# A change to a kernel

A Trainium2 kernel in raw Bass. Each change is traced through the code before it is run; then its result is given, and at the end why.

## The inputs

From the reference program:

~~~python
kernel_name = 'mk_flamingo_gated_d2_seqx_r8_75bba5'
~~~

The reference program's inputs, by name, type and shape:

~~~text
x: float32 [4, 256, 256]
ctx_1024: float32 [4, 256, 128]
fside_BxSx2_0: float32 [4, 256, 2]
g_xattn: float32 [2]
g_ffn: float32 [2]
L0_xattn_in_proj_w: float32 [256, 128]
L0_xattn_conv_w: float32 [256, 4]
L0_xattn_conv_b: float32 [256]
L0_xattn_x_proj_w: float32 [40, 256]
L0_xattn_dt_proj_w: float32 [256, 8]
L0_xattn_dt_proj_b: float32 [256]
L0_xattn_A_log: float32 [256, 16]
L0_xattn_D: float32 [256]
L0_ffn_Wg: float32 [8, 256, 256]
L0_ffn_Wu: float32 [8, 256, 256]
L0_ffn_Wd: float32 [8, 256, 256]
L0_ffn_Wr: float32 [256, 8]
L0_ffn_temperature: float32 [1]
L1_xattn_Wq: float32 [256, 256]
L1_xattn_Wkv: float32 [128, 512]
L1_xattn_Wout: float32 [256, 256]
L1_xattn_bout: float32 [256]
L1_ffn_gate_w: float32 [256, 8]
L1_ffn_gate_b: float32 [8]
L1_ffn_w1: float32 [8, 256, 1024]
L1_ffn_b1: float32 [8, 1024]
L1_ffn_w2: float32 [8, 1024, 256]
L1_ffn_b2: float32 [8, 256]
~~~

## The kernel

This version passes the check below. Parts that the changes do not touch are left out, as marked.

~~~python
from contextlib import ExitStack
import numpy as np
import concourse.bass as bass
from concourse import mybir
ALU = mybir.AluOpType
ACT = mybir.ActivationFunctionType
F32 = mybir.dt.float32
BF16 = mybir.dt.bfloat16
F32R = mybir.dt.float32r
AX = mybir.AxisListType
P = 128
BATCH, SEQ, DM = 4, 256, 256
NT = BATCH * SEQ // P
TOK = BATCH * SEQ
CTX = 128
DI, DS, DC, DR = 256, 16, 4, 8
EXPERTS = 8
F0, F1 = 256, 1024
HEADS, HD = 32, 8
EPS = 1e-5
GOLDEN = 1.0 / np.e
LOWER, UPPER = 0.5 - np.log(4.0 / 3.0), 0.5
FAR = 1e36
SLOT_TILES = 2 * TOK // P + EXPERTS - 1
TWO_PI = 2.0 * np.pi
ARENA = 34208
TABLES = ARENA - 4352
SLOT_WORDS = 2 * 32 * 256 // 2
ROUND = 1.5 * 2.0 ** 23
def constants():
    ident = np.eye(P, dtype=np.float32)
    rows = np.tile(np.eye(32, dtype=np.float32), (3, 1))
    before = np.zeros((P, EXPERTS, EXPERTS), np.float32)
# ... lines 34 to 42 left out
    numbers = np.concatenate([np.tile(np.arange(P, dtype=np.float32), (P, 1)), part, part + 2 * TOK + P,
                              np.tile(np.float32(code), (P, 1)), np.tile(np.float32(tile), (P, 1))], axis=1)
    return {"ident": ident, "rows": rows, "before": before, "freq": freq, "lower": lower, "numbers": numbers}
def program(nc, a, out, upto=99):
    ctx = ExitStack()
    with ctx:
        def sb(name, shape, dt=F32):
            return ctx.enter_context(nc.sbuf_tensor(name, shape, dt))
        def sem(name):
            return ctx.enter_context(nc.semaphore(name))
        ps = ctx.enter_context(nc.psum_tensor("ps", [P, 8, 512], F32))
        X = sb("X", [P, NT, DM])
# ... lines 55 to 58 left out
        before = sb("before", [P, EXPERTS, EXPERTS])
# ... lines 60 to 72 left out
        with (nc.sbuf_tensor("gu_r", [P, 2, 2, 2, 2, F0], F32R) as gu_r,
              nc.sbuf_tensor("xr", [P, 2, 2, TOK], F32R) as xr):
# ... lines 75 to 77 left out
            def __init__(self, start=0, memory=None):
                self.used = start
                self.memory = arena if memory is None else memory
# ... lines 81 to 105 left out
        set_up = sem("set_up")
        stored = sem("stored")
        dve_order = sem("dve_order")
        act_order = sem("act_order")
        L = {n: sem("ln_" + n) for n in ["stat", "agg", "var", "rstd", "xn", "xnT_ps", "xnT"]}
        def ln_dve(dve, n, early=False):
            ln_stats(dve, n, early)
            ln_scale(dve, n)
        def ln_tile_stats(dve, tiles):
            for t in tiles:
                nc.vector.bn_stats(stats[:, t, :], X[:, t, :]).then_inc(L["stat"], 1)
        def ln_stats(dve, n, early=False):
            if not early:
                ln_tile_stats(dve, range(NT))
            for t in range(NT):
                dve.wait_ge(L["stat"], NT * n + t + 1)
                nc.vector.bn_aggr(meanvar[:, t, :], stats[:, t, :]).then_inc(L["agg"], 1)
            dve.wait_ge(L["agg"], NT * n + NT)
            nc.vector.tensor_scalar(vareps[:, :], meanvar[:, :, 1], EPS, None, ALU.add).then_inc(L["var"], 1)
        def ln_scale(dve, n):
            dve.wait_ge(L["rstd"], n + 1)
            for t in range(NT):
                nc.vector.tensor_scalar(xn[:, t, :], X[:, t, :], meanvar[:, t, 0:1], rstd[:, t:t + 1],
                                        ALU.subtract, ALU.mult).then_inc(L["xn"], 1)
        def ln_pool(pool, n):
            pool.wait_ge(L["var"], n + 1)
            nc.gpsimd.tensor_tensor(rstd[:, :], vareps[:, :], minushalf[:, :], ALU.pow).then_inc(L["rstd"], 1)
        def ln_pe(pe, n):
            for th in range(2):
                pe.wait_ge(L["xn"], NT * n + 4 * th + 4)
                for c in range(2):
                    for q in range(4):
                        mm = nc.tensor.transpose(ps[:, 2 * th + c, q * P:(q + 1) * P],
                                                 xn[:, 4 * th + q, c * P:(c + 1) * P], ident[:, :])
                    mm.then_inc(L["xnT_ps"], 1)
        def ln_act(act, n):
            for th in range(2):
                for c in range(2):
                    act.wait_ge(L["xnT_ps"], 4 * (n - 1) + 2 * th + c + 1)
                    nc.scalar.copy(xnT[:, c, th * 512:(th + 1) * 512], ps[:, 2 * th + c, :]).then_inc(L["xnT"], 1)
# ... lines 146 to 181 left out
        S = {n: sem("ssm_" + n) for n in names}
# ... lines 183 to 311 left out
            def spread(bank, row, done):
                for th in range(2):
                    mm = nc.tensor.matmul(ps[:, bank + th, :], rows_bf[:, row, :], bc3[:, th * 512:(th + 1) * 512],
                                          start=True, stop=True)
                mm.then_inc(done, 1)
            def add_y(e):
                for th in range(2):
                    mm = nc.tensor.matmul(ps[:, 4 + 2 * e + th, :], ident[:, :], hC[:, e, th * 512:(th + 1) * 512],
                                          start=False, stop=False, skip_group_check=True)
                mm.then_inc(S["Y"], 1)
# ... lines 322 to 331 left out
            def step(n, more=True):
                if more:
                    pe.wait_ge(S["dBu"], 2 * n + 2)
                    spread(0, n + 1, S["B"])
                pe.wait_ge(S["hC"], 2 * n + 1)
                add_y(0)
                pe.wait_ge(S["hC"], 2 * n + 2)
                if more:
                    spread(2, DS + n + 1, S["C"])
                add_y(1)
# ... lines 342 to 401 left out
        SSM_LOADS = 8
# ... lines 403 to 409 left out
        def link(ins):
            step_count[0] += 1
            ins.then_inc(dve_order, 1)
            return step_count[0]
        def then(dve, ins):
            dve.wait_ge(dve_order, link(ins))
# ... lines 416 to 430 left out
        def by_tile(row):
            return per_tile[:, row, :].unsqueeze(2).to_broadcast([P, NT, EXPERTS])
# ... lines 433 to 439 left out
        M = {n: sem("moe0_" + n) for n in ["d0", "d1", "w_hi", "w_lo", "x_hi", "x_lo", "router", "lg", "tanh", "dist",
                    "exp", "w0", "w1", "gu", "silu", "h", "dn", "acc", "ready"]}
        def gate0_pe(pe):
            pe.wait_ge(L["xnT"], 4)
            pe.wait_ge(M["router"], 16)
            for t in range(NT):
                for c in range(2):
                    mm = nc.tensor.matmul(ps[:, 7, t * EXPERTS:(t + 1) * EXPERTS], xnT[:, c, t * P:(t + 1) * P],
                                          router0[:, c, :], start=(c == 0), stop=(c == 1))
            mm.then_inc(M["lg"], 1)
        def gate0_act(act):
            th, dist, w, fb = (golden[:, k, :, :] for k in range(4))
            split_x_act(act)
            high_act(act, 0, 32)
            act.wait_ge(M["ready"], 1)
            act.wait_ge(M["lg"], 1)
            lg = ps[:, 7, 0:NT * EXPERTS].rearrange("p (t e) -> p t e", t=NT)
# ... lines 457 to 460 left out
        def gate0_dve(dve):
# ... lines 462 to 464 left out
            then(dve, v.reciprocal(temp[:, :], temp[:, :]))
            v.tensor_scalar(halfrt[:, :], temp[:, :], 0.5, None, ALU.mult).then_inc(M["ready"], 1)
            for t in range(NT):
                link(v.tensor_copy(before_all[:, t, :], before[:, :, :].rearrange("p e j -> p (e j)")))
# ... lines 469 to 495 left out
        def split_x_act(act):
            for c in range(2):
                act.wait_ge(L["xnT"], 3 + c)
                nc.scalar.copy(xr[:, 0, c, :], xnT[:, c, :]).then_inc(M["x_hi"], 1)
        def split_x_dve(dve):
            for c in range(2):
                dve.wait_ge(M["x_hi"], c + 1)
                nc.vector.tensor_tensor(xr[:, 1, c, :], xnT[:, c, :], xr[:, 0, c, :].bitcast(F32), ALU.subtract
                                        ).then_inc(M["x_lo"], 1)
        def high_act(act, slot, landed):
            act.wait_ge(M[f"w{slot}"], landed)
            nc.scalar.copy(gu_r[:, slot, 0, :, :, :].rearrange("p g c n -> p (g c n)"),
                           gu_w[:, slot, :, :, :].rearrange("p g c n -> p (g c n)")).then_inc(M["w_hi"], 1)
        def low_dve(dve, slot, e):
            dve.wait_ge(M["w_hi"], e + 1)
            nc.vector.tensor_tensor(gu_r[:, slot, 1, :, :, :].rearrange("p g c n -> p (g c n)"),
                                    gu_w[:, slot, :, :, :].rearrange("p g c n -> p (g c n)"),
                                    gu_r[:, slot, 0, :, :, :].rearrange("p g c n -> p (g c n)").bitcast(F32),
                                    ALU.subtract).then_inc(M["w_lo"], 1)
        def moe0_sp(sp):
            def load_up(e, slot):
                one = bass.ds(e, 1)
                for k, n in enumerate(["L0_ffn_Wg", "L0_ffn_Wu"]):
                    sp.dma_start(gu_w[:, slot, k, :, :], a[n][one, :, :].rearrange("o (k p) f -> p (o k) f", p=P)
                                 ).then_inc(M[f"w{slot}"], 16)
            def load_down(e, slot):
                one = bass.ds(e, 1)
                sp.dma_start(d_w[:, slot, :, :], a["L0_ffn_Wd"][one, :, :].rearrange("o (k p) f -> p (o k) f", p=P)
                             ).then_inc(M[f"d{slot}"], 16)
# ... lines 525 to 535 left out
        def moe0_pe(pe):
# ... lines 537 to 549 left out
            def down(k, q, w_wait):
# ... lines 551 to 553 left out
                pe.wait_ge(M["h"], 2 * k + 4)
                pe.wait_ge(M["acc"], 4 * k + 4)
                for t in range(4):
                    for f in range(2):
# ... lines 558 to 561 left out
            def turn(i, last):
                for q in range(4):
                    if not (last and q == 3):
                        up(4 * i + q + 1, (q + 1) % 4, 2 * i + (q + 1) // 2 + 1)
                    down(4 * i + q, q, 16 * i + 16)
# ... lines 567 to 588 left out
        def moe0_dve(dve):
            def hidden(k, q):
                for f in range(2):
                    dve.wait_ge(M["silu"], 2 * k + f + 1)
                    dve.wait_ge(M["dn"], k + 1)
                    nc.vector.tensor_tensor(h0[:, q % 2, f, :], silu[:, f, :], ps[:, 2 * f + 1, :],
                                            ALU.mult).then_inc(M["h"], 1)
            def add(i, q):
                th = q % 2
                dve.wait_ge(M["dn"], 4 * i + q + 3)
                dve.wait_ge(M["acc"], 8 + 16 * i + 4 * q - 4)
                for t in range(4):
                    tile = 4 * th + t
                    nc.vector.scalar_tensor_tensor(X[:, tile, :], ps[:, 4 + 2 * th + t // 2, (t % 2) * 256:(t % 2) * 256 + 256],
                                                   comb[:, tile, bass.ds(2 * i + q // 2, 1)], X[:, tile, :],
                                                   ALU.mult, ALU.add).then_inc(M["acc"], 1)
            def turn(i, last):
                for q in range(4):
# ... lines 607 to 613 left out
                    if last and q >= 2:
                        dve.wait_ge(M["acc"], 8 + 8 * EXPERTS - 4 * (3 - q))
                        ln_tile_stats(dve, range(4 * (q - 2), 4 * (q - 2) + 4))
            dve.sem_inc(M["h"], 2)
            dve.sem_inc(M["acc"], 8)
            hidden(0, 0)
            with dve.Fori(0, EXPERTS // 2 - 1) as i:
                turn(i, False)
            turn(EXPERTS // 2 - 1, True)
            dve.wait_ge(M["acc"], 8 + 8 * EXPERTS)
        r1 = Region()
        qk1 = r1("qk1", [P, 2, HEADS, SEQ], BF16)
# ... lines 626 to 643 left out
        parts_d = nc.dram_tensor("parts_d", [2, 3, DM, TOK], BF16, kind="Internal").ap()
        max_d = nc.dram_tensor("max_d", [BATCH, 3, HEADS, SEQ], BF16, kind="Internal").ap()
        GROUPS = HEADS // 4
        T = {n: sem("att_" + n) for n in ["unit0", "unit1", "ang", "red", "sin", "w", "sw", "proj", "rope", "part",
# ... lines 648 to 650 left out
        def att_sp_weights(sp):
            sp.dma_start(wq[:, :, :], a["L1_xattn_Wq"].rearrange("(k p) n -> p k n", p=P)).then_inc(T["w"], 16)
            sp.dma_start(wkv[:, :], a["L1_xattn_Wkv"]).then_inc(T["w"], 16)
            sp.dma_start(wout[:, :, :], a["L1_xattn_Wout"].rearrange("(k p) n -> p k n", p=P)).then_inc(T["w"], 16)
        def store_parts(sp, un):
            dst = parts_d[1 - un // 2, :, (un % 2) * P:(un % 2 + 1) * P, :].rearrange("i p t -> p i t")
            sp.dma_start(dst, parts[un % 2]).then_inc(T[f"sent{un % 2}"], 16)
        def load_rows(sp, b, k, unit=None):
            heads = slice(0, HEADS) if unit is None else slice(unit * HEADS // 2, (unit + 1) * HEADS // 2)
            done = T[f"qk{b % 3}"] if unit is None else T[f"unit{unit}"]
            for i in range(3):
                for j in range(3):
                    r = (3 * i + j) * HD
                    src = parts_d[k, j if k else i, heads.start * HD:heads.stop * HD, b * SEQ:(b + 1) * SEQ]
                    sp.dma_start(qk_rows[b % 3][r:r + HD, k, heads, :], src.rearrange("(h d) t -> d h t", d=HD)
                                 ).then_inc(done, 16)
        def ones_of(sp, slot):
            sp.dma_start(ka[slot][72:75, :, :], minus_one[:, :].unsqueeze(1).to_broadcast([3, HEADS, SEQ])
                         ).then_inc(T[f"qk{slot}"], 16)
        def keys_sp(sp):
            sp.dma_start(bout[:, :], a["L1_xattn_bout"].unsqueeze(0)).then_inc(T["bout"], 16)
            sp.wait_ge(T["part"], 6)
            for un in range(2):
                store_parts(sp, un)
            sp.wait_ge(T["blank"], 1)
            ones_of(sp, 0)
            sp.wait_ge(T["sent0"], 16)
            sp.wait_ge(T["sent1"], 16)
            load_rows(sp, 0, 1)
        def att_sp(sp):
# ... lines 681 to 685 left out
            def put_max(b):
                sp.wait_ge(T["mrow"], b + 1)
                sp.dma_start(max_d[b].rearrange("i h t -> h i t"), m_parts).then_inc(T["msent"], 16)
                sp.wait_ge(T["msent"], 16 * (b + 1))
                sp.dma_start(qa[b % 3][72:75, :, :], max_d[b]).then_inc(T["mput"], 16)
# ... lines 691 to 707 left out
            for e in range(2):
                load_expert(sp, e)
            put_max(3)
        def angles_pe(pe):
            pe.wait_ge(ld_pos, 16)
            for th in range(2):
                mm = nc.tensor.matmul(ps[:, th, :], freq[:, :], posT[:, th * 512:(th + 1) * 512], start=True, stop=True)
            mm.then_inc(T["ang"], 1)
# ... lines 716 to 731 left out
        def angles_copy_act(act):
            act.wait_ge(T["ang"], 1)
            nc.scalar.copy(sin[:, :], ps[:, 0:2, :].rearrange("p a b -> p (a b)")).then_inc(T["red"], 1)
        def angles_abs_act(act):
            act.wait_ge(T["red"], 7)
            nc.scalar.activation(cos[:, :], sin[:, :], ACT.Abs).then_inc(T["sin"], 1)
        def angles_sin_act(act):
            nc.scalar.activation(sin[:, :], sin[:, :], ACT.Sin).then_inc(T["sin"], 1)
            act.wait_ge(T["red"], 8)
            nc.scalar.activation(cos[:, :], cos[:, :], ACT.Sin).then_inc(T["sin"], 1)
        def kv_act(act):
            for k in range(6):
                act.wait_ge(T["kv"], k + 1)
                dst = raw[:, k // 2, k % 2, :] if k < 4 else vv[:, 4 * (k - 4):4 * (k - 4) + 4, :].rearrange("p a b -> p (a b)")
                nc.scalar.copy(dst, ps[:, 4 + 2 * (k % 2):6 + 2 * (k % 2), :].rearrange("p a b -> p (a b)")
                               ).then_inc(T["raw"], 1)
# ... lines 748 to 771 left out
        def blank_rows(pool, slot):
            nc.gpsimd.memset(qk_rows[slot][64:P, :, :, :].rearrange("p a b c -> p (a b c)").bitcast(F32), 0.0
                             ).then_inc(T["blank"], 1)
            pool.wait_ge(T["blank"], slot + 1)
# ... lines 776 to 797 left out
        def att_pe(pe):
# ... lines 799 to 808 left out
            def A(b, hd, par, n):
                pe.wait_ge(T["max"], n + 1)
                for qt in range(2):
                    mm = nc.tensor.matmul(ps[:, par, qt * 256:(qt + 1) * 256],
                                          one(qa[b % 3][:, :, qt * P:(qt + 1) * P], hd),
                                          one(ka[b % 3][:, :, :], hd), start=True, stop=True)
                mm.then_inc(T["A"], 1)
            def B(b, hd, pair, n, js=(0, 1)):
                if js[0] == 0:
                    pe.wait_ge(T["exp"], n + 1)
                for j in js:
                    for kc in range(2):
                        mm = nc.tensor.matmul(ps[:, 2 + 2 * pair + j, kc * 256:(kc + 1) * 256],
                                              one(ka[b % 3][:, :, kc * P:(kc + 1) * P], hd + j),
                                              one(qa[b % 3][:, :, :], hd + j), start=True, stop=True)
                if js[-1] == 1:
                    mm.then_inc(T["B"], 1)
# ... lines 826 to 836 left out
            def max_rows(b):
                pe.wait_ge(T["max"], HEADS * (b + 1) + 2)
                for qt in range(2):
                    mm = nc.tensor.transpose(ps[0:32, 7, qt * P:(qt + 1) * P], mx[:, b % 2, qt, :], ident[:, :])
                mm.then_inc(T["mT"], 1)
            def turn(b, i, ahead, at, last):
                for s in range(2):
                    G = 8 * b + 2 * i + s
# ... lines 845 to 911 left out
        def one(view, hd):
            if isinstance(hd, int):
                return view[:, hd, :]
            return view[:, bass.ds(hd, 1), :].rearrange("r o n -> r (o n)")
# ... lines 916 to 918 left out
            def exps(s, G):
                for p in range(2):
                    act.wait_ge(T["B"], 2 * G + p + 1)
                    act.wait_ge(T["pv"], G + 1)
                    nc.scalar.activation(probs[:, 2 * s + p, :, :, :].rearrange("p a b c -> p (a b c)"),
                                         ps[:, 2 + 2 * p:4 + 2 * p, :].rearrange("p a b -> p (a b)"), ACT.Exp,
                                         scale=float(1.0 / np.sqrt(np.float32(HD)))).then_inc(T["exp"], 1)
            def evac(g, G):
                act.wait_ge(T["pv"], G + 1 + 2)
                nc.scalar.copy(o_rows[:, bass.ds(g, 1), :].rearrange("p a b -> p (a b)"), ps[:, 6, 0:256]
                               ).then_inc(T["o"], 1)
            def turn(b, i, last):
                for s in range(2):
                    if not (last and s == 1):
                        exps((s + 1) % 2, 8 * b + 2 * i + s + 1)
                    evac(2 * i + s, 8 * b + 2 * i + s)
# ... lines 935 to 940 left out
                turn(b, GROUPS // 2 - 1, True)
            for k in range(4):
                act.wait_ge(T["aT_ps"], k + 1)
                th, c = k // 2, k % 2
                nc.scalar.copy(attnT[:, c, th * 512:(th + 1) * 512], ps[:, k, :]).then_inc(T["aT"], 1)
        def att_dve(dve):
            v = nc.vector
            dve.wait_ge(T["sin"], 3)
            dve.wait_ge(T["part"], 6)
            for un in range(2, 4):
                base = 4 * (un % 2)
                pr = parts[un % 2]
                dve.wait_ge(T["proj"], 2 * un - 3)
                v.tensor_tensor(
                    rope_a, ps[:, base:base + 2, :].rearrange("p a b -> p (a b)"), cos[:, :], ALU.mult).then_inc(T["rope"], 1)
                dve.wait_ge(T["proj"], 2 * un - 2)
                v.tensor_tensor(rope_b, ps[:, base + 2:base + 4, :].rearrange("p a b -> p (a b)"), sin[:, :],
                                ALU.mult).then_inc(T["rope"], 1)
                dve.wait_ge(T["rope"], 2 * un - 2)
                then(dve, v.tensor_tensor(rope_a, rope_a, rope_b, ALU.add))
                dve.wait_ge(T[f"sent{un % 2}"], 16)
                v.tensor_copy(pr[:, 0, :], rope_a).then_inc(T["part"], 1)
                dve.wait_ge(T["part"], 3 * un + 1)
                then(dve, v.tensor_tensor(rope_b, rope_a, pr[:, 0, :], ALU.subtract))
                v.tensor_copy(pr[:, 1, :], rope_b).then_inc(T["part"], 1)
                dve.wait_ge(T["part"], 3 * un + 2)
                v.tensor_tensor(pr[:, 2, :], rope_b, pr[:, 1, :], ALU.subtract).then_inc(T["part"], 1)
                dve.wait_ge(T["part"], 3 * un + 3)
            dve.sem_inc(T["max"], 2)
            def head_max(slot, hd, par, n):
                dve.wait_ge(T["A"], n + 1)
                at = slice(hd, hd + 1) if isinstance(hd, int) else bass.ds(hd, 1)
                v.tensor_reduce(mx[:, slot, :, at].rearrange("p a o -> p (a o)"),
                                ps[:, par, :].rearrange("p (a k) -> p a k", a=2), AX.X, ALU.max).then_inc(T["max"], 1)
            def max_split(b):
                dve.wait_ge(T["mT"], b + 1)
                if b:
                    dve.wait_ge(T["msent"], 16 * b)
                then(dve, v.tensor_copy(m_rest[:, 0, :], ps[0:32, 7, 0:256]))
                then(dve, v.tensor_copy(m_parts[:, 0, :], m_rest[:, 0, :]))
                then(dve, v.tensor_tensor(m_rest[:, 1, :], m_rest[:, 0, :], m_parts[:, 0, :], ALU.subtract))
                then(dve, v.tensor_copy(m_parts[:, 1, :], m_rest[:, 1, :]))
                v.tensor_tensor(m_parts[:, 2, :], m_rest[:, 1, :], m_parts[:, 1, :], ALU.subtract).then_inc(T["mrow"], 1)
            with dve.Fori(0, HEADS // 2) as i:
                for j in range(2):
                    head_max(0, 2 * i + j, j, 2 * i + j)
            max_split(0)
            for hd in range(8):
                head_max(1, hd, hd % 2, HEADS + hd)
            for b in range(BATCH):
                if b + 1 < BATCH:
                    with dve.Fori(4, HEADS // 2) as i:
                        for j in range(2):
                            head_max((b + 1) % 2, 2 * i + j, j, HEADS * (b + 1) + 2 * i + j)
                    max_split(b + 1)
                if b + 2 < BATCH:
                    for hd in range(8):
                        head_max(b % 2, hd, hd % 2, HEADS * (b + 2) + hd)
                for gg in range(GROUPS // 2):
                    dve.wait_ge(T["oT"], 4 * b + gg + 1)
                    o = ps[:, 7, :].rearrange("p (m c) -> p m c", c=32)
                    then(dve, v.reciprocal(recip16, o[:, :, HD:HD + 1]))
                    for qt in range(2):
                        dst = attn[:, 2 * b + qt, 64 * gg:64 * gg + 64].rearrange("p (m c) -> p m c", c=HD)
                        ins = v.tensor_tensor(dst, o[:, 8 * qt:8 * qt + 8, 0:HD],
                                              recip16[:, 8 * qt:8 * qt + 8, :].to_broadcast([P, 8, HD]), ALU.mult)
                        if qt == 0:
                            link(ins)
                    ins.then_inc(T["attn"], 1)
            for t in range(NT):
                dve.wait_ge(T["out"], t // 2 + 1)
                o = ps[:, 4 + (t // 2) % 2 + 2 * (t // 4), (t % 2) * 256:(t % 2) * 256 + 256]
                v.scalar_tensor_tensor(X[:, t, :], o, tg[:, 1:2], X[:, t, :], ALU.mult, ALU.add).then_inc(T["X3"], 1)
                if t % 2:
                    dve.wait_ge(T["X3"], t + 1)
                    ln_tile_stats(dve, range(t - 1, t + 1))
        def att_pool(pool):
            g = nc.gpsimd
            g.memset(v_pad.rearrange("p a b c d -> p (a b c d)"), 0.0).then_inc(T["setv"], 1)
            pool.wait_ge(T["setv"], 1)
            g.memset(v_pad[:, :, :, :, HD:HD + 1].rearrange("p a b c d -> p (a b c) d"), 1.0).then_inc(T["setv"], 1)
            pool.wait_ge(T["setv"], 2)
            pool.wait_ge(T["raw"], 6)
            for b in range(BATCH):
                with pool.Fori(0, GROUPS // 2) as i:
                    for s in range(2):
                        pool.wait_ge(T["pv"], 8 * b + 2 * i + s + 1)
                        src = vv[:, 2 * b:2 * b + 2, bass.ds(32 * (2 * i + s), 32)]
                        for kc in range(2):
                            ins = g.tensor_copy(v_pad[:, s, kc, :, 0:HD], src[:, kc, :].rearrange("p (h d) -> p h d", d=HD))
                            if kc == 0:
                                ins.then_inc(T["setv"], 1)
                        ins.then_inc(T["vpad"], 1)
        r2 = Region()
        w_sb = r2("w_sb", [P, EXPERTS, 2, 2 * F1])
        r2 = Region(0, arena_high)
        router1 = r2("router1", [P, 2, EXPERTS])
        gate_b = r2("gate_b", [1, EXPERTS])
        b2_sb = r2("b2_sb", [EXPERTS, DM])
        b1_rows = r2("b1_rows", [EXPERTS * F1 // P, P])
        b1_sb = r2("b1_sb", [P, EXPERTS, F1 // P])
        lower = r2("lower", [P, P])
        ones = r2("ones", [P, P])
        numbers = r2("numbers", [P, P + 2 + 4 * NT])
        count_up, part_no, spare_row = numbers[:, 0:P], numbers[:, P:P + 1], numbers[:, P + 1:P + 2]
        code_no, tile_of = numbers[:, P + 2:P + 2 + 2 * NT], numbers[:, P + 2 + 2 * NT:P + 2 + 4 * NT]
        combT = r2("combT", [EXPERTS, TOK])
        soft = r2("soft", [P, 2, NT, EXPERTS])
        chosen = r2("chosen", [P, NT + 1, EXPERTS])
        place = r2("place", [P, NT + 1, EXPERTS])
        masked = r2("masked", [P, 2, NT, EXPERTS])
        hit = r2("hit", [P, 2, NT, EXPERTS])
        tiles = r2("tiles", [P, EXPERTS])
        in_front = r2("in_front", [P, EXPERTS, EXPERTS])
        first = r2("first", [P, EXPERTS])
        base = r2("base", [P, EXPERTS])
        slot_f = r2("slot_f", [P, 2, NT])
        slot_hi = r2("slot_hi", [P, 2, NT])
        slot_lo = r2("slot_lo", [P, 2, NT])
        at_lo = r2("at_lo", [P, 2 * NT, P], BF16)
        at_hi = r2("at_hi", [P, 2 * NT, SLOT_TILES + 1])
        what = r2("what", [P, 2 * NT, 3, SLOT_TILES + 1], BF16)
        found = r2("found", [P, 3, SLOT_TILES + 1])
        goes_f = r2("goes_f", [P, 2, SLOT_TILES + 1])
        token_i = r2("token_i", [P, SLOT_TILES + 1], mybir.dt.int32)
        goes_i = r2("goes_i", [P, SLOT_TILES + 1], mybir.dt.int32)
        pair_w = r2("pair_w", [P, 2, NT])
        reached = r2("reached", [1, SLOT_TILES, EXPERTS])
        owner_f = r2("owner_f", [1, SLOT_TILES])
        owner = r2("owner", [1, SLOT_TILES], mybir.dt.int32)
        xt_in = r2("xt_in", [P, DM])
        xt = r2("xt", [P, 2, P])
        pre = r2("pre", [P, F1])
        h1 = r2("h1", [P, F1 // P, P])
        y_sb = r2("y_sb", [P, DM])
        blank = sb("blank", [P, DM])
        got = [xn[:, :, :], xnT.rearrange("p k n -> p (k n)").rearrange("p (c d) -> p c d", c=NT)]
        xn_d = nc.dram_tensor("xn_d", [TOK, DM], F32, kind="Internal").ap()
        y_d = nc.dram_tensor("y_d", [2 * TOK + P, DM], F32, kind="Internal").ap()
        NONE = 4096.0
        HF = F1 // P
        N = {n: sem("moe1_" + n) for n in ["xn_d", "what", "found_ps", "small", "lg", "sub", "exp", "comb", "cT_ps", "cT",
                    "bias", "acc", "blank", "chosen", "place_ps", "slots", "owner", "w_ready",
                    "xin", "xt_ps", "xt", "up", "pre", "hT", "hb", "h", "dn", "y", "y_out"] + [f"w{e}" for e in range(EXPERTS)] + [f"got{k}" for k in range(4)]}
        def load_expert(sp, e):
            for k, (n, rows_of) in enumerate([("L1_ffn_w1", 2), ("L1_ffn_w2", F1 // P)]):
                sp.dma_start(w_sb[:, e, k, :].rearrange("p (k f) -> p k f", k=rows_of),
                             a[n][e].rearrange("(k p) f -> p k f", p=P)).then_inc(N[f"w{e}"], 16)
        def moe1_sp(sp):
            sp.wait_ge(T["X3"], NT)
            sp.dma_start(router1[:, :, :], a["L1_ffn_gate_w"].rearrange("(k p) e -> p k e", p=P)).then_inc(N["small"], 16)
            sp.dma_start(gate_b[:, :], a["L1_ffn_gate_b"].unsqueeze(0)).then_inc(N["small"], 16)
            sp.dma_start(b2_sb[:, :], a["L1_ffn_b2"]).then_inc(N["small"], 16)
            sp.dma_start(b1_rows[:, :], a["L1_ffn_b1"].rearrange("e (f p) -> (e f) p", p=P)).then_inc(N["small"], 16)
            sp.dma_start(lower[:, :], a["lower"]).then_inc(N["small"], 16)
            sp.dma_start(numbers[:, :], a["numbers"]).then_inc(N["small"], 16)
            sp.wait_ge(L["xn"], 4 * NT)
            sp.dma_start(xn_d.rearrange("(t p) d -> p t d", p=P), xn[:, :, :]).then_inc(N["xn_d"], 16)
            for e in range(2, 4):
                load_expert(sp, e)
            sp.wait_ge(N["xt_ps"], 1)
            for e in range(4, EXPERTS):
                load_expert(sp, e)
            for e in range(EXPERTS):
                sp.wait_ge(N[f"w{e}"], 32)
                sp.sem_inc(N["w_ready"], 1)
            sp.sem_inc(N["w_ready"], SLOT_TILES - EXPERTS)
            sp.wait_ge(N["y_out"], 16 * SLOT_TILES)
            rows_of = y_d[0:2 * TOK, :].rearrange("(c p) d -> p c d", p=P)
            for k in range(4):
                sp.dma_start(got[k // 2][:, 4 * (k % 2):4 * (k % 2) + 4, :], rows_of[:, 4 * k:4 * k + 4, :]
                             ).then_inc(N[f"got{k}"], 16)
        def gate1_pe(pe):
            pe.wait_ge(L["xnT"], 12)
            pe.wait_ge(N["small"], 96)
            nc.tensor.transpose(ps[:, 7, 128:192], b1_rows[:, :], ident[0:64, 0:64])
            for t in range(NT):
                o = ps[:, 7, t * EXPERTS:(t + 1) * EXPERTS]
                for c in range(2):
                    nc.tensor.matmul(o, xnT[:, c, t * P:(t + 1) * P], router1[:, c, :], start=(c == 0), stop=False)
                mm = nc.tensor.matmul(o, ones_row[:, :], gate_b[:, :], start=False, stop=True)
            mm.then_inc(N["lg"], 1)
            pe.wait_ge(N["chosen"], 2)
            nc.tensor.matmul(ps[:, 5, 0:(NT + 1) * EXPERTS], lower[:, :], chosen[:, :, :].rearrange("p t e -> p (t e)"),
                             start=True, stop=False, skip_group_check=True)
            for t in range(NT):
                mm = nc.tensor.matmul(ps[:, 5, (t + 1) * EXPERTS:(NT + 1) * EXPERTS].rearrange("p (t e) -> p t e", e=EXPERTS),
                                      ones[:, :], chosen[:, t:t + 1, :].to_broadcast([P, NT - t, EXPERTS]),
                                      start=False, stop=(t == NT - 1), skip_group_check=True)
            mm.then_inc(N["place_ps"], 1)
            pe.wait_ge(N["what"], 1)
            for c in range(2 * NT):
                mm = nc.tensor.matmul(ps[:, 4, 0:3 * (SLOT_TILES + 1)], at_lo[:, c, :],
                                      what[:, c, :, :].rearrange("p g n -> p (g n)"), start=(c == 0), stop=(c == 2 * NT - 1))
            mm.then_inc(N["found_ps"], 1)
        def gate1_act(act):
            act.wait_ge(N["sub"], 1)
            nc.scalar.activation(soft[:, 1, :, :], soft[:, 0, :, :], ACT.Exp).then_inc(N["exp"], 1)
        def gate1_dve(dve):
            v = nc.vector
            lg, ex = (soft[:, k, :, :] for k in range(2))
            msk = chosen[:, 0:NT, :]
            v.memset(ones[:, :], 1.0).then_inc(N["chosen"], 1)
            link(v.memset(chosen[:, NT, :], 0.0))
            dve.wait_ge(N["lg"], 1)
            then(dve, v.tensor_copy(lg, ps[:, 7, 0:NT * EXPERTS].rearrange("p (t e) -> p t e", t=NT)))
            then(dve, v.tensor_reduce(per_tile[:, 0, :], lg, AX.X, ALU.max))
            v.tensor_tensor(lg, lg, by_tile(0), ALU.subtract).then_inc(N["sub"], 1)
            dve.wait_ge(N["exp"], 1)
            then(dve, v.tensor_reduce(per_tile[:, 0, :], ex, AX.X, ALU.add))
            then(dve, v.reciprocal(per_tile[:, 1, :], per_tile[:, 0, :]))
            then(dve, v.tensor_tensor(ex, ex, by_tile(1), ALU.mult))
            top2(dve, ex, msk)
            dve.sem_inc(N["chosen"], 1)
            then(dve, v.tensor_tensor(ex, ex, msk, ALU.mult))
            then(dve, v.tensor_reduce(per_tile[:, 2, :], ex, AX.X, ALU.add))
            then(dve, v.reciprocal(per_tile[:, 3, :], per_tile[:, 2, :]))
            then(dve, v.tensor_scalar(per_tile[:, 3, :], per_tile[:, 3, :], tg[:, 3:4], None, ALU.mult))
            link(v.tensor_tensor(comb[:, :, :], ex, by_tile(3), ALU.mult))
            dve.wait_ge(N["place_ps"], 1)
            then(dve, v.tensor_copy(place[:, :, :], ps[:, 5, 0:(NT + 1) * EXPERTS].rearrange("p (t e) -> p t e", e=EXPERTS)))
            then(dve, v.tensor_scalar(tiles[:, :], place[:, NT, :], 1.0 / P, 63.5 / P, ALU.mult, ALU.add))
            then(dve, v.tensor_scalar(tiles[:, :], tiles[:, :], ROUND, None, ALU.add))
            then(dve, v.tensor_scalar(tiles[:, :], tiles[:, :], ROUND, 1.0, ALU.subtract, ALU.max))
            then(dve, v.tensor_tensor(in_front[:, :, :], before[:, :, :],
                                      tiles[:, :].unsqueeze(1).to_broadcast([P, EXPERTS, EXPERTS]), ALU.mult))
            then(dve, v.tensor_reduce(first[:, :], in_front[:, :, :], AX.X, ALU.add))
            then(dve, v.tensor_scalar(base[:, :], first[:, :], float(P), None, ALU.mult))
            then(dve, v.tensor_tensor(place[:, 0:NT, :], place[:, 0:NT, :],
                                      base[:, :].unsqueeze(1).to_broadcast([P, NT, EXPERTS]), ALU.add))
            link(v.scalar_tensor_tensor(masked[:, 0, :, :], place[:, 0:NT, :], NONE, msk, ALU.subtract, ALU.mult))
            then(dve, v.tensor_tensor(masked[:, 1, :, :], place[:, 0:NT, :], msk, ALU.mult))
            link(v.tensor_reduce(slot_f[:, 0, :], masked[:, 0, :, :], AX.X, ALU.min))
            then(dve, v.tensor_reduce(slot_f[:, 1, :], masked[:, 1, :, :], AX.X, ALU.max))
            then(dve, v.tensor_scalar(slot_f[:, 0, :], slot_f[:, 0, :], NONE, None, ALU.add))
            then(dve, v.tensor_scalar(slot_hi[:, :, :], slot_f[:, :, :], 1.0 / P, -63.5 / P, ALU.mult, ALU.add))
            then(dve, v.tensor_scalar(slot_hi[:, :, :], slot_hi[:, :, :], ROUND, None, ALU.add))
            then(dve, v.tensor_scalar(slot_hi[:, :, :], slot_hi[:, :, :], ROUND, None, ALU.subtract))
            link(v.scalar_tensor_tensor(slot_lo[:, :, :], slot_hi[:, :, :], -float(P), slot_f[:, :, :], ALU.mult, ALU.add))
            tiles_up = SLOT_TILES + 1
            hi_all = slot_hi[:, :, :].rearrange("p k t -> p (k t)").unsqueeze(2).to_broadcast([P, 2 * NT, tiles_up])
            then(dve, v.tensor_tensor(at_hi[:, :, :], hi_all,
                                      count_up[:, 0:tiles_up].unsqueeze(1).to_broadcast([P, 2 * NT, tiles_up]), ALU.is_equal))
            lo_all = slot_lo[:, :, :].rearrange("p k t -> p (k t)")
            link(v.tensor_scalar(what[:, :, 0, :], at_hi[:, :, :], part_no, None, ALU.mult))
            for g, by in ((1, code_no), (2, tile_of)):
                link(v.tensor_tensor(what[:, :, g, :], at_hi[:, :, :],
                                     by.unsqueeze(2).to_broadcast([P, 2 * NT, tiles_up]), ALU.mult))
            for k in range(2):
                link(v.tensor_tensor(at_lo[:, k * NT:(k + 1) * NT, :], lo_all[:, k * NT:(k + 1) * NT].unsqueeze(2).to_broadcast([P, NT, P]),
                                     count_up.unsqueeze(1).to_broadcast([P, NT, P]), ALU.is_equal))
            dve.wait_ge(dve_order, step_count[0])
            dve.sem_inc(N["what"], 1)
            then(dve, v.tensor_tensor(reached[:, :, :], first[0:1, :].unsqueeze(1).to_broadcast([1, SLOT_TILES, EXPERTS]),
                                      count_up[0:1, 0:SLOT_TILES].unsqueeze(2).to_broadcast([1, SLOT_TILES, EXPERTS]),
                                      ALU.is_le))
            then(dve, v.tensor_reduce(owner_f[:, :], reached[:, :, :], AX.X, ALU.add))
            then(dve, v.tensor_scalar(owner[:, :], owner_f[:, :], -1.0, None, ALU.add))
            dve.sem_inc(N["owner"], 1)
            dve.wait_ge(N["found_ps"], 1)
            then(dve, v.tensor_copy(found[:, :, :], ps[:, 4, 0:3 * tiles_up].rearrange("p (g n) -> p g n", g=3)))
            link(v.scalar_tensor_tensor(goes_f[:, 0, :], found[:, 2, :], float(P), found[:, 0, :], ALU.mult, ALU.add))
            link(v.tensor_scalar(goes_f[:, 1, :], found[:, 1, :], 0.0, spare_row, ALU.is_equal, ALU.mult))
            then(dve, v.scalar_tensor_tensor(found[:, 1, :], found[:, 1, :], float(P), found[:, 0, :], ALU.mult, ALU.add))
            link(v.tensor_copy(token_i[:, :], goes_f[:, 0, :]))
            then(dve, v.scalar_tensor_tensor(goes_i[:, :], found[:, 1, :], -float(P), goes_f[:, 1, :], ALU.add, ALU.add))
            dve.sem_inc(N["slots"], 1)
            for k in range(2):
                link(v.scalar_tensor_tensor(hit[:, k, :, :], masked[:, k, :, :], NONE * (1 - k),
                                            slot_f[:, k, :].unsqueeze(2).to_broadcast([P, NT, EXPERTS]),
                                            ALU.add, ALU.is_equal))
            dve.wait_ge(dve_order, step_count[0])
            for k in range(2):
                link(v.tensor_tensor(hit[:, k, :, :], hit[:, k, :, :], comb[:, :, :], ALU.mult))
            dve.wait_ge(dve_order, step_count[0])
            for k in range(2):
                link(v.tensor_reduce(pair_w[:, k, :], hit[:, k, :, :], AX.X, ALU.add))
            link(v.tensor_copy(b1_sb[:, :, :].rearrange("p e f -> p (e f)"), ps[:, 7, 128:192]))
            dve.wait_ge(dve_order, step_count[0])
            dve.sem_inc(N["comb"], 1)
        def bias_pe(pe):
            pe.wait_ge(N["comb"], 1)
            pe.wait_ge(N["y"], SLOT_TILES)
            pe.wait_ge(N["xt"], SLOT_TILES)
            for t in range(NT):
                mm = nc.tensor.transpose(ps[0:EXPERTS, 4 + t // 4, (t % 4) * P:(t % 4 + 1) * P], comb[:, t, :], ident[:, :])
            mm.then_inc(N["cT_ps"], 1)
            pe.wait_ge(N["cT"], 2)
            for t in range(NT):
                mm = nc.tensor.matmul(ps[:, 4 + t // 2, (t % 2) * 256:(t % 2) * 256 + 256], combT[:, t * P:(t + 1) * P],
                                      b2_sb[:, :], start=True, stop=True)
            mm.then_inc(N["bias"], 1)
        def bias_dve(dve):
            dve.wait_ge(N["bias"], 1)
            for t in range(NT):
                nc.vector.tensor_tensor(X[:, t, :], X[:, t, :], ps[:, 4 + t // 2, (t % 2) * 256:(t % 2) * 256 + 256],
                                        ALU.add).then_inc(N["acc"], 1)
        def bias_act(act):
            act.wait_ge(N["cT_ps"], 1)
            for k in range(2):
                nc.scalar.copy(combT[:, k * 512:(k + 1) * 512], ps[0:EXPERTS, 4 + k, :]).then_inc(N["cT"], 1)
        def moe1_pool(pool):
            def gather(i):
                nc.gpsimd.indirect_dma_start(xt_in[:, :], None, xn_d[:, :],
                                             bass.IndirectOffsetOnAxis(ap=token_i[:, i:i + 1], axis=0)
                                             ).then_inc(N["xin"], 16)
            pool.wait_ge(N["xn_d"], 16)
            pool.wait_ge(N["slots"], 1)
            gather(0)
            for i in range(1, 3):
                pool.wait_ge(N["xt_ps"], i)
                gather(i)
            for i in range(SLOT_TILES):
                if i + 3 < SLOT_TILES:
                    pool.wait_ge(N["xt_ps"], i + 3)
                    gather(i + 3)
                pool.wait_ge(N["y"], i + 1)
                nc.gpsimd.indirect_dma_start(y_d[:, :], bass.IndirectOffsetOnAxis(ap=goes_i[:, i:i + 1], axis=0),
                                             y_sb[:, :], None).then_inc(N["y_out"], 16)
        def expert_of(tile, engine):
            return nc.values_load(owner[:, tile:tile + 1] if isinstance(tile, int) else owner[:, bass.ds(tile, 1)],
                                  engines=[engine], min_val=0, max_val=EXPERTS - 1,
                                  skip_runtime_bounds_check_because="a count of the experts, from 1, less one")
        def moe1_pe(pe):
            def rows_in(i):
                pe.wait_ge(N["xin"], 16 * i + 16)
                for c in range(2):
                    mm = nc.tensor.transpose(ps[:, 6, c * P:(c + 1) * P], xt_in[:, c * P:(c + 1) * P], ident[:, :])
                mm.then_inc(N["xt_ps"], 1)
            def up(i, e):
                pe.wait_ge(N["w_ready"], i + 1)
                pe.wait_ge(N["xt"], i + 1)
                for half in range(2):
                    for c in range(2):
                        mm = nc.tensor.matmul(ps[:, half, :], xt[:, c, :],
                                              w_sb[:, bass.ds(e, 1), 0, c * F1 + half * 512:c * F1 + (half + 1) * 512].rearrange("p o n -> p (o n)"),
                                              start=(c == 0), stop=(c == 1))
                    mm.then_inc(N["up"], 1)
            def turn_hidden(i):
                for half in range(2):
                    pe.wait_ge(N["pre"], 2 * i + half + 1)
                    for q in range(4):
                        f = 4 * half + q
                        mm = nc.tensor.transpose(ps[:, 2 + half, q * P:(q + 1) * P], pre[:, f * P:(f + 1) * P], ident[:, :])
                    mm.then_inc(N["hT"], 1)
            def down(i, e):
                pe.wait_ge(N["h"], 2 * i + 2)
                for f in range(HF):
                    mm = nc.tensor.matmul(ps[:, 4, 0:DM], h1[:, f, :],
                                          w_sb[:, bass.ds(e, 1), 1, f * DM:(f + 1) * DM].rearrange("p o n -> p (o n)"),
                                          start=(f == 0), stop=(f == HF - 1))
                mm.then_inc(N["dn"], 1)
            pe.wait_ge(N["owner"], 1)
            pe.wait_ge(N["slots"], 1)
            rows_in(0)
            up(0, expert_of(0, mybir.EngineType.PE))
            rows_in(1)
            turn_hidden(0)
            def turn(i, ups, rows):
                e, e_next = expert_of(i, mybir.EngineType.PE), expert_of(i + 1, mybir.EngineType.PE) if ups else None
                if ups:
                    up(i + 1, e_next)
                if rows:
                    rows_in(i + 2)
                down(i, e)
                if ups:
                    turn_hidden(i + 1)
            with pe.Fori(0, SLOT_TILES - 2) as i:
                turn(i, True, True)
            turn(SLOT_TILES - 2, True, False)
            turn(SLOT_TILES - 1, False, False)
        def moe1_act(act):
            def copy_pre(i):
                for half in range(2):
                    act.wait_ge(N["up"], 2 * i + half + 1)
                    nc.scalar.copy(pre[:, half * 512:(half + 1) * 512], ps[:, half, :]).then_inc(N["pre"], 1)
            def gelu(i):
                for half in range(2):
                    act.wait_ge(N["hb"], 2 * i + half + 1)
                    part = h1[:, 4 * half:4 * half + 4, :]
                    nc.scalar.activation(part, part, ACT.Gelu_apprx_tanh).then_inc(N["h"], 1)
            copy_pre(0)
            gelu(0)
            with act.Fori(1, SLOT_TILES) as i:
                copy_pre(i)
                gelu(i)
        def moe1_dve(dve):
            v = nc.vector
            def rows_out(i):
                dve.wait_ge(N["xt_ps"], i + 1)
                if not isinstance(i, int) or i:
                    dve.wait_ge(N["up"], 2 * i)
                v.tensor_copy(xt[:, :, :].rearrange("p c n -> p (c n)"), ps[:, 6, 0:DM]).then_inc(N["xt"], 1)
            def add_bias(i):
                e = expert_of(i, mybir.EngineType.DVE)
                if not isinstance(i, int) or i:
                    dve.wait_ge(N["dn"], i)
                for half in range(2):
                    dve.wait_ge(N["hT"], 2 * i + half + 1)
                    bias = b1_sb[:, bass.ds(e, 1), 4 * half:4 * half + 4].rearrange("p o f -> p (o f)")
                    v.tensor_tensor(h1[:, 4 * half:4 * half + 4, :],
                                    ps[:, 2 + half, :].rearrange("p (f n) -> p f n", f=4),
                                    bias.unsqueeze(2).to_broadcast([P, 4, P]), ALU.add).then_inc(N["hb"], 1)
            def result(i):
                if not isinstance(i, int) or i:
                    dve.wait_ge(N["y_out"], 16 * i)
                dve.wait_ge(N["dn"], i + 1)
                v.tensor_copy(y_sb[:, :], ps[:, 4, 0:DM]).then_inc(N["y"], 1)
            rows_out(0)
            rows_out(1)
            add_bias(0)
            rows_out(2)
            result(0)
            add_bias(1)
            with dve.Fori(1, SLOT_TILES - 2) as i:
                rows_out(i + 2)
                result(i)
                add_bias(i + 1)
            result(SLOT_TILES - 2)
            add_bias(SLOT_TILES - 1)
            result(SLOT_TILES - 1)
        def results_dve(dve):
            v = nc.vector
            for t in range(NT):
                dve.wait_ge(N[f"got{t // 2}"], 16)
                for k in range(2):
                    dve.wait_ge(N["acc"], NT + 2 * t + k if k else NT)
                    v.scalar_tensor_tensor(X[:, t, :], got[t // 4][:, 2 * (t % 4) + k, :], pair_w[:, k, t:t + 1], X[:, t, :],
                                           ALU.mult, ALU.add).then_inc(N["acc"], 1)
            dve.wait_ge(N["acc"], 3 * NT)
        block = ctx.enter_context(nc.Block())
        @block.sync
        def _(sp):
            sp.dma_start(ident[:, :], a["ident"]).then_inc(ld_const, 16)
            sp.dma_start(ctx_in[:, :, :], a["ctx_1024"].rearrange("b (h p) d -> p (b h) d", p=P)).then_inc(ld_ctx, 16)
            sp.dma_start(in_w[:, :, :], a["L0_xattn_in_proj_w"].rearrange("(e p) d -> p e d", p=P)).then_inc(ld_ssm, 16)
            sp.dma_start(x_w[:, :], a["L0_xattn_x_proj_w"]).then_inc(ld_ssm, 16)
            sp.dma_start(dt_w[:, :, :], a["L0_xattn_dt_proj_w"].rearrange("(e p) d -> p e d", p=P)).then_inc(ld_ssm, 16)
            sp.dma_start(cols[:, :, 0:DC], a["L0_xattn_conv_w"].rearrange("(e p) d -> p e d", p=P)).then_inc(ld_ssm, 16)
            for k, n in enumerate(["conv_b", "dt_proj_b", "D"]):
                sp.dma_start(cols[:, :, DC + k:DC + k + 1],
                             a["L0_xattn_" + n].rearrange("(e p o) -> p e o", p=P, o=1),
                             allow_slow_non_contiguous=True).then_inc(ld_ssm, 16)
            sp.dma_start(a_log[:, :, :], a["L0_xattn_A_log"].rearrange("(e p) d -> p e d", p=P)).then_inc(ld_ssm, 16)
            sp.dma_start(gates[:, 0:2], a["g_xattn"].unsqueeze(0).to_broadcast([P, 2])).then_inc(ld_gate, 16)
            sp.dma_start(gates[:, 2:4], a["g_ffn"].unsqueeze(0).to_broadcast([P, 2])).then_inc(ld_gate, 16)
            sp.dma_start(temp[:, :], a["L0_ffn_temperature"].unsqueeze(0).to_broadcast([P, 1])).then_inc(ld_gate, 16)
            sp.dma_start(rows[:, :], a["rows"]).then_inc(ld_const, 16)
            sp.dma_start(before[:, :, :], a["before"]).then_inc(ld_const, 16)
            sp.dma_start(freq[:, :], a["freq"]).then_inc(ld_const, 16)
            sp.dma_start(X[:, :, :], a["x"].rearrange("b (h p) d -> p (b h) d", p=P)).then_inc(ld_x, 16)
            sp.dma_start(posT[:, :], a["fside_BxSx2_0"].rearrange("b s a -> a (b s)"),
                         allow_slow_non_contiguous=True).then_inc(ld_pos, 16)
            att_sp_weights(sp)
            sp.wait_ge(N["blank"], 1)
            if upto >= 2:
                moe0_sp(sp)
            if upto >= 3:
                keys_sp(sp)
            if upto == 2:
                sp.wait_ge(M["acc"], 8 + 8 * EXPERTS)
            if upto >= 3:
                att_sp(sp)
                sp.wait_ge(T["X3"], NT)
            if upto >= 4:
                moe1_sp(sp)
                sp.wait_ge(N["acc"], 3 * NT)
            sp.wait_ge(S["X1"], NT)
            sp.dma_start(out.rearrange("b (h p) d -> p (b h) d", p=P), X[:, :, :]).then_inc(stored, 16)
            sp.wait_ge(stored, 16)
        @block.vector
        def _(dve):
            nc.vector.memset(minushalf[:, :], -0.5).then_inc(set_up, 1)
            nc.vector.memset(ones_row[:, :], 1.0).then_inc(set_up, 1)
            nc.vector.memset(blank[:, :], 0.0).then_inc(N["blank"], 1)
            ssm_dve(dve)
            if upto >= 2:
                ln_dve(dve, 1)
                gate0_dve(dve)
                moe0_dve(dve)
            if upto >= 3:
                ln_dve(dve, 2, early=True)
                att_dve(dve)
            if upto >= 4:
                ln_dve(dve, 3, early=True)
                gate1_dve(dve)
                moe1_dve(dve)
                bias_dve(dve)
                results_dve(dve)
        @block.gpsimd
        def _(pool):
            pool.wait_ge(set_up, 3)
            ln_pool(pool, 0)
            pool.wait_ge(ld_const, 16 * 4)
            nc.gpsimd.tensor_copy(rows_bf[:, :, :], rows[:, :].unsqueeze(2).to_broadcast([96, 32, P])).then_inc(S["rows"], 1)
            pool.wait_ge(S["rows"], 1)
            angles_pool(pool)
            if upto >= 2:
                ln_pool(pool, 1)
            if upto >= 3:
                keys_pool(pool)
                ln_pool(pool, 2)
                pool.wait_ge(M["acc"], 8 + 8 * EXPERTS)
                pool.wait_ge(L["rstd"], 3)
                blank_rows(pool, 1)
                blank_rows(pool, 2)
                att_pool(pool)
            if upto >= 4:
                ln_pool(pool, 3)
                moe1_pool(pool)
        @block.scalar
        def _(act):
            ssm_act(act)
            if upto >= 3:
                kv_act(act)
            if upto >= 2:
                ln_act(act, 1)
                gate0_act(act)
                moe0_act(act)
            if upto >= 3:
                ln_act(act, 2)
                att_act(act)
            if upto >= 4:
                ln_act(act, 3)
                gate1_act(act)
                moe1_act(act)
                bias_act(act)
        @block.tensor
        def _(pe):
            ssm_pe(pe)
            if upto >= 3:
                kv_pe(pe)
            if upto >= 2:
                ln_pe(pe, 1)
                gate0_pe(pe)
                moe0_pe(pe)
            if upto >= 3:
                ln_pe(pe, 2)
                att_pe(pe)
            if upto >= 4:
                ln_pe(pe, 3)
                gate1_pe(pe)
                moe1_pe(pe)
                bias_pe(pe)
def kernel(_upto=99, **inputs):
    import concourse.bacc as bacc
    from concourse.bass_utils import run_bass_kernel_spmd as run
    nc = bacc.Bacc("TRN2", target_bir_lowering=False, num_devices=1)
    arrays, args = {}, {}
    for name, value in {**inputs, **constants()}.items():
        v = np.ascontiguousarray(value)
        arrays["in_" + name] = v
        args[name] = nc.dram_tensor("in_" + name, v.shape, mybir.dt.from_np(v.dtype), kind="ExternalInput").ap()
    out = nc.dram_tensor("out_x", (BATCH, SEQ, DM), F32, kind="ExternalOutput").ap()
    program(nc, args, out, _upto)
    return run(nc, [arrays], core_ids=[0]).results[0]["out_x"]
~~~

## The check

Each version is built for the chip and then run in the instruction-level simulator with its race detector on. The run must end, and the outputs must be finite and agree with the reference within bounds. A version can fail by a data race, a semaphore race, a deadlock, NaN or inf, wrong values, a read of memory that it has not written, or a refusal by the build. The simulator fills memory that was never written with NaN and refuses most reads of bytes that still belong to an earlier tile.

## Change 1, to the kernel above

~~~diff
--- before.py
+++ after.py
@@ -1098,8 +1098,8 @@
             sp.dma_start(xn_d.rearrange("(t p) d -> p t d", p=P), xn[:, :, :]).then_inc(N["xn_d"], 16)
             for e in range(2, 4):
                 load_expert(sp, e)
-            sp.wait_ge(N["xt_ps"], 1)
             for e in range(4, EXPERTS):
+                sp.wait_ge(N["xt_ps"], e - 2)
                 load_expert(sp, e)
             for e in range(EXPERTS):
                 sp.wait_ge(N[f"w{e}"], 32)
@@ -1404,10 +1404,14 @@
                 sp.wait_ge(T["X3"], NT)
             if upto >= 4:
                 moe1_sp(sp)
-                sp.wait_ge(N["acc"], 3 * NT)
+                pass
             sp.wait_ge(S["X1"], NT)
-            sp.dma_start(out.rearrange("b (h p) d -> p (b h) d", p=P), X[:, :, :]).then_inc(stored, 16)
-            sp.wait_ge(stored, 16)
+            out_rows = out.rearrange("b (h p) d -> p (b h) d", p=P)
+            for k in range(4):
+                if upto >= 4:
+                    sp.wait_ge(N["acc"], NT + 4 * k + 4)
+                sp.dma_start(out_rows[:, 2 * k:2 * k + 2, :], X[:, 2 * k:2 * k + 2, :]).then_inc(stored, 16)
+            sp.wait_ge(stored, 64)
         @block.vector
         def _(dve):
             nc.vector.memset(minushalf[:, :], -0.5).then_inc(set_up, 1)
~~~

### Trace

1. The diff, hunk by hunk.
 - Hunk 1, in `moe1_sp`: the single `sp.wait_ge(N["xt_ps"], 1)` ahead of the loads of experts 4 to 7 is replaced by one wait per expert, `sp.wait_ge(N["xt_ps"], e - 2)`. It touches semaphore `xt_ps` and the slots `w_sb[:, 4..7]`.
 - Hunk 2, in the sync block: `sp.wait_ge(N["acc"], 3 * NT)` becomes `pass`. The one store of `X` becomes four stores of two tiles each, behind `N["acc"] >= NT + 4 * k + 4`, and the last wait on `stored` goes from 16 to 64.

2. Hunk 1, the values. With `EXPERTS` = 8, e runs over 4, 5, 6, 7, so SP waits for `xt_ps` of 2, 3, 4 and 5 in turn. These waits stand in SP's own program order, before the lines
 `sp.wait_ge(N[f"w{e}"], 32)` / `sp.sem_inc(N["w_ready"], 1)`
 and before `sp.sem_inc(N["w_ready"], SLOT_TILES - EXPERTS)`. So no `w_ready` increment printed in `moe1_sp` can happen until `xt_ps` has reached 5.

3. Who increments `xt_ps`? Only `rows_in`, with `mm.then_inc(N["xt_ps"], 1)` on its second transpose: one per call. `rows_out` on DVE and the gathers on Pool only wait on it. Value 2 therefore needs the second call, `rows_in(1)`.

4. What stands before `rows_in(1)` on PE? The order in `moe1_pe` is:
 `pe.wait_ge(N["owner"], 1)`, `pe.wait_ge(N["slots"], 1)`, `rows_in(0)`, `up(0, ...)`, `rows_in(1)`, `turn_hidden(0)`.
 `rows_in(0)` waits for `xin` >= 16, which `gather(0)` supplies without any wait on `xt_ps`, and it brings `xt_ps` to 1. Then `up(0, e)` begins with `pe.wait_ge(N["w_ready"], i + 1)`, which is `w_ready` >= 1.

5. Does anything else raise `w_ready`? The printed lines that name it are the creation in `N`, the two `sem_inc` calls of `moe1_sp`, and the wait in `up`. The total is 8 + (`SLOT_TILES` - 8) = `SLOT_TILES`. `SLOT_TILES` = 2 * 1024 // 128 + 7 = 23, and the last `up` is `up(22)`, which waits for 23. The printed increments thus account for exactly the count that PE consumes, and no further source is called for. Parts of `att_sp` and others are left out and are not guessed at.

6. The first trip by hand. `xt_ps` = 1, `w_ready` = 0. SP, at e = 4, waits for `xt_ps` >= 2. PE, in `up(0)`, waits for `w_ready` >= 1. SP's increment lies behind its wait; PE's second `rows_in` lies behind its own. Could PE pass the blocked wait to issue the transposes of `rows_in(1)`? The wait is an instruction of PE's own stream ahead of them. The reorder window that the Trainium skill gives TensorE pulls only weight loads ahead, while matmuls start and complete in program order. The cycle is closed: neither engine moves.

7. Do the other engines break it? Pool issues `gather(0)`, then waits for `xt_ps` >= 1 and issues `gather(1)`, then stops at `xt_ps` >= 2. DVE runs `rows_out(0)` and stops in `rows_out(1)` at `xt_ps` >= 2. ACT stops in `copy_pre(0)` at `up` >= 1. None of them increments `w_ready` or `xt_ps`. Under the old line the wait was 1, which `rows_in(0)` alone meets before `up(0)`; that is where the passing version escaped the cycle.

8. Are the delayed loads a hazard in memory before that? Each new wait is at least as strong as the old one, so the bytes of `w_sb` are written no earlier than before. No race comes from this hunk.

9. Hunk 2, the counts. `bias_dve` brings `acc` to NT = 8. `results_dve` adds two per tile in tile order, so tile t is finished at 8 + 2t + 2. For k = 0 the store takes tiles 0 and 1 and needs 8 + 4 = 12, and the wait is 12. For k = 1 tiles 2 and 3 need 16, and the wait is 16. For k = 3 tiles 6 and 7 need 24, and the wait is 24 = 3 * NT. The DVE queue is strict FIFO, so the counts rise in tile order.

10. Hunk 2, the stores. The slices `2 * k:2 * k + 2` of `out_rows` and `X` cover 8 tiles without overlap, and later DVE writes touch other tiles. Four stores of 16 give `stored` = 64, and only the full sum is awaited. This part closes, but SP never gets as far.

11. Weighing. The only fault found is the cycle of steps 4 to 6. It holds on every schedule and with any data, since the tile count is fixed and PE always calls `up(0)` before `rows_in(1)`. It comes before the changed stores. The forecast is that SP and PE wait on each other for ever in the second MoE layer, and the run ends as a deadlock.

Verdict before the run: it deadlocks (chance of passing: 2 in 100).

### Result

The version deadlocked.

~~~text
DeadlockException: Deadlock detected!
simulate(): machine quiescent with 10 timeline(s) still parked — deadlock:
  Core 0: PE waits for SP, SP waits for PE.
  The program has branches, so an instruction said to be still to come may never run.
  Core 0: PE is stuck at I-5486 (EventSemaphore, just before kernel.py:1275): moe1_w_ready (Sem229) is 0 and must be >= 1. SP I-270 (EventSemaphore, just after kernel.py:1087) would add 1, but comes 8 instructions after I-258, where SP is stuck; 8 more instructions would add to it.
  Core 0: SP is stuck at I-258 (DMACopy, kernel.py:1087): moe1_xt_ps (Sem231) is 1 and must be >= 2. PE I-5517 (Matmult, kernel.py:1268) would add 1, but comes 10 instructions after I-5486, where PE is stuck; 1 more instruction would add to it.
  Core 0: PL is stuck at I-1891 (RegisterMove, just before kernel.py:1244): moe1_xt_ps (Sem231) is 1 and must be >= 2. PE I-5517 (Matmult, kernel.py:1268) would add 1, but comes 10 instructions after I-5486, where PE is stuck; 1 more instruction would add to it.
  Core 0: DVE is stuck at I-1423 (EventSemaphore, just before kernel.py:1333): moe1_xt_ps (Sem231) is 1 and must be >= 2. PE I-5517 (Mat
~~~

## Trying a fix

Step 6 of the trace found this cycle: PE at `w_ready` 0, needing 1; SP at `xt_ps` 1, needing 2. The new waits precede every increment. The repair must supply `w_ready` 1 to 4, for experts not loaded behind those waits, before the first wait.

~~~diff
--- before.py
+++ after.py
@@ -1099,8 +1099,11 @@
             for e in range(2, 4):
                 load_expert(sp, e)
+            for e in range(4):
+                sp.wait_ge(N[f"w{e}"], 32)
+                sp.sem_inc(N["w_ready"], 1)
             for e in range(4, EXPERTS):
                 sp.wait_ge(N["xt_ps"], e - 2)
                 load_expert(sp, e)
-            for e in range(EXPERTS):
+            for e in range(4, EXPERTS):
                 sp.wait_ge(N[f"w{e}"], 32)
                 sp.sem_inc(N["w_ready"], 1)
~~~

The largest awaited `xt_ps` is 5, from `rows_in(4)`, which follows `up(3)` and needs only `w_ready` 4. That count now comes first. The total stays 23, and each expert still lands before its count. `tiles` is at least 1 per expert, so tile i never needs an expert above i. The remaining risk is the four stores, which the deadlock hid; their slices and counts match the tile order. Chance of passing: 91 in 100.

The patched version passed the check.

The pass confirms that releasing `w_ready` 1 to 4 ahead of the staggered loads cures the deadlock, and that the rest ends with right values, though not on a chip. It adds more order than needed: the load of expert 4 now waits until experts 0 to 3 have landed, where the first wait needs only `w_ready` 1. That overlap is given up. The sentence that the repair must supply `w_ready` 1 to 4 before the first wait was too strong: counts 2, 3 and 4 are first needed for the waits of experts 5, 6 and 7, and could be released between the waits. No run tested the split store alone.

## Why change 1 failed

The rule comes from the code: no engine may wait for work that one of its own later increments must release. The old wait for `xt_ps` >= 1 kept it, because `rows_in(0)` meets that count before `up(0)`. A chip would hang too: the Trainium skill's page on debugging hangs lists unsatisfiable semaphore waits as a cause.

The trace in hindsight. The forecast was right. Steps 4 to 6 decided it and hold. Step 5's total recounts to 8 + 15 = 23, and the message agrees that SP has one increment plus 8 more instructions to come. Step 7's stops for Pool and DVE match the message; its stop for ACT is not in the printed part. Steps 9 and 10 on the split store named no fault. The deadlocked run never reached those lines; the patched version leaves them as they were and passed in the simulator. Step 5 set aside left-out code openly, and the message's account of the increments bears it out.

To carry over. When a wait is added, raised or moved, list the increments that follow it on that engine, and check whether the engine that must satisfy the wait needs one of them first, directly or through another engine.
